# A change to a kernel

A Trainium2 kernel in Tile for eight cores. Each change is traced through the code before it is run; then its result is given, and at the end why.

## The inputs

From the reference program:

~~~python
kernel_name = 'mk_xattn_ffn_d1_seqx_r8_694b48'
~~~

The reference program's inputs, by name, type and shape, before any split over the cores:

~~~text
x: bfloat16 [8, 256, 128]
ctx_2048: bfloat16 [8, 512, 256]
L0_xattn_w_qkv: bfloat16 [384, 128]
L0_xattn_w_proj: bfloat16 [128, 128]
L0_xattn_b_proj: bfloat16 [128]
L0_ffn_conf_w: bfloat16 [8, 128]
L0_ffn_conf_b: bfloat16 [8]
L0_ffn_gate_w: bfloat16 [8, 512, 128]
L0_ffn_up_w: bfloat16 [8, 512, 128]
L0_ffn_down_w: bfloat16 [8, 128, 512]
L0_ffn_wealth: bfloat16 [8]
~~~

## The kernel

This version passes the check below.

~~~python
from concourse import bass, mybir
from concourse.masks import make_identity
F32 = mybir.dt.float32
BF = mybir.dt.bfloat16
ACT = mybir.ActivationFunctionType
ALU = mybir.AluOpType
AX = mybir.AxisListType
ENG = mybir.EngineType
SAFE = 60.0
GROUPS = [list(range(8))]
def input_shard_spec():
    d = ("core_a", "core_b", "hbm")
    return {
        "x": (d, None, None),
        "ctx_2048": (d, None, None),
        "L0_ffn_gate_w": (d, None, None),
        "L0_ffn_up_w": (d, None, None),
        "L0_ffn_down_w": (d, None, None),
    }
def kernel(tc, ins, outs):
    nc = tc.nc
    out = outs[0]
    x, ctx = ins["x"], ins["ctx_2048"]
    NI = 2
    with (
        tc.sbuf_pool(name="const", bufs=1) as cp,
        tc.sbuf_pool(name="work", bufs=3) as wp,
        tc.sbuf_pool(name="pexp", bufs=9) as pp,
        tc.psum_pool(name="psS", bufs=3) as psS,
        tc.psum_pool(name="psA", bufs=2) as psA,
    ):
        x_sb = cp.tile([128, 2, 128], BF, name="x_sb")
        wq_sb = cp.tile([128, 3, 128], BF, name="wq_sb")
        ctx_sb = cp.tile([128, 4, 256], BF, name="ctx_sb")
        nc.sync.dma_start(out=x_sb[:, 0, :], in_=x[0, 0:128, :])
        nc.sync.dma_start(out=wq_sb[:], in_=ins["L0_xattn_w_qkv"][:, :].rearrange("(t p) c -> p t c", p=128))
        nc.sync.dma_start(out=ctx_sb[:], in_=ctx[0].rearrange("(t p) c -> p t c", p=128))
        nc.sync.dma_start(out=x_sb[:, 1, :], in_=x[0, 128:256, :])
        gw_sb = cp.tile([128, 4, 128], BF, name="gw_sb")
        uw_sb = cp.tile([128, 4, 128], BF, name="uw_sb")
        dw_sb = cp.tile([128, 512], BF, name="dw_sb")
        nc.sync.dma_start(out=gw_sb[:], in_=ins["L0_ffn_gate_w"][0].rearrange("(t p) c -> p t c", p=128))
        nc.sync.dma_start(out=uw_sb[:], in_=ins["L0_ffn_up_w"][0].rearrange("(t p) c -> p t c", p=128))
        nc.sync.dma_start(out=dw_sb[:], in_=ins["L0_ffn_down_w"][0])
        wp_sb = cp.tile([128, 128], BF, name="wp_sb")
        nc.sync.dma_start(out=wp_sb[:], in_=ins["L0_xattn_w_proj"][:, :])
        cw_sb = cp.tile([8, 128], BF, name="cw_sb")
        nc.sync.dma_start(out=cw_sb[:], in_=ins["L0_ffn_conf_w"][:, :])
        bp_sb = cp.tile([128, 128], BF, name="bp_sb")
        nc.sync.dma_start(out=bp_sb[:], in_=ins["L0_xattn_b_proj"][:].partition_broadcast(128))
        cb_sb = cp.tile([1, 8], BF, name="cb_sb")
        nc.sync.dma_start(out=cb_sb[:], in_=ins["L0_ffn_conf_b"][:].unsqueeze(0))
        we_sb = cp.tile([128, 8], BF, name="we_sb")
        nc.sync.dma_start(out=we_sb[:], in_=ins["L0_ffn_wealth"][:].partition_broadcast(128))
        with tc.manual_schedule(engines={ENG.PE, ENG.Activation, ENG.DVE, ENG.Pool}):
            ident = cp.tile([128, 128], BF, name="ident")
            msk = cp.tile([128, 16], BF, name="msk")
            warm = cp.tile([128, 512], BF, name="warm")
            epst = cp.tile([128, 1], F32, name="epst")
            ones1 = cp.tile([1, 128], BF, name="ones1")
            hwe = cp.tile([128, 8], F32, name="hwe")
            neghalf = cp.tile([128, 1], F32, name="neghalf")
            vx = cp.tile([128, 6, 16, 9], BF, name="vx")
            iota8 = cp.tile([128, 8], F32, name="iota8")
            okt = cp.tile([16, 2], BF, name="okt")
            aT_fb = cp.tile([128, 256], BF, name="aT_fb")
            nc.vector.memset(warm[:], 0.0)
            nc.vector.memset(epst[:], 1e-5)
            wqm = cp.tile([128, 544], BF, name="wqm")
            nc.vector.memset(wqm[:], 0.0)
            qfull = cp.tile([128, 2, 16, 128], BF, name="qfull")
            nc.vector.memset(qfull[:, 0], 0.0)
            make_identity(nc, ident[:])
            nc.gpsimd.memset(msk[:], 1.0)
            nc.gpsimd.affine_select(out=msk[:], in_=msk[:], pattern=[[-8, 16]], base=0, channel_multiplier=1, compare_op=ALU.is_ge, fill=0.0)
            nc.gpsimd.affine_select(out=msk[:], in_=msk[:], pattern=[[8, 16]], base=7, channel_multiplier=-1, compare_op=ALU.is_ge, fill=0.0)
            nc.gpsimd.memset(neghalf[:], -0.5)
            nc.gpsimd.memset(ones1[:], 1.0)
            nc.gpsimd.memset(vx[:, :, :, 8:9], 1.0)
            nc.gpsimd.iota(iota8[:], pattern=[[1, 8]], base=0, channel_multiplier=0, allow_small_or_imprecise_dtypes=True)
            def ln_first(src):
                st = wp.tile([128, 6], F32, name="st")
                nc.vector.bn_stats(out=st[:], in_=src)
                return st
            def ln_second(st, act=False):
                mv = wp.tile([128, 2], F32, name="mv")
                rs = wp.tile([128, 1], F32, name="rs")
                nc.vector.bn_aggr(out=mv[:], in_=st[:])
                if act:
                    nc.scalar.activation(out=rs[:], in_=mv[:, 1:2], func=ACT.Sqrt, bias=epst[:])
                    nc.vector.reciprocal(out=rs[:], in_=rs[:])
                else:
                    nc.vector.tensor_scalar(out=mv[:, 1:2], in0=mv[:, 1:2], scalar1=1e-5, scalar2=None, op0=ALU.add)
                    nc.gpsimd.tensor_tensor(out=rs[:], in0=mv[:, 1:2], in1=neghalf[:], op=ALU.pow)
                return mv, rs
            def ln_apply(src, dst, mv, rs):
                nc.vector.tensor_scalar(out=dst, in0=src, scalar1=mv[:, 0:1], scalar2=rs[:], op0=ALU.subtract, op1=ALU.mult)
            xn = cp.tile([128, 2, 128], BF, name="xn")
            wqT = cp.tile([128, 3, 128], BF, name="wqT")
            kT = cp.tile([128, 768], BF, name="kT")
            xnT = cp.tile([128, 256], BF, name="xnT")
            qT = cp.tile([128, 256], BF, name="qT")
            qblk = cp.tile([128, 2, 4, 128], BF, name="qblk")
            def warm_up(n):
                ps = psS.tile([128, 2, 512], F32, name="wps", tag="s")
                for i in range(n):
                    nc.tensor.matmul(ps[:, 0, :], warm[:, 0:128], warm[:], start=True, stop=True)
            def xn_transpose(t):
                ps = psA.tile([128, 128], BF, name="pst", tag="a")
                nc.tensor.transpose(ps[:], xn[:, t, :], ident[:])
                nc.vector.tensor_copy(out=xnT[:, t * 128:(t + 1) * 128], in_=ps[:])
            def q_block(t, ps, fills):
                for j in range(4):
                    nc.tensor.matmul(ps(j), wqm[:, j * 128:(j + 1) * 128], xnT[:, t * 128:(t + 1) * 128], start=True, stop=True)
                fills()
            def q_spread(t):
                for hq in range(4):
                    r = slice(hq * 32, hq * 32 + 32)
                    nc.vector.tensor_copy(out=qfull[r, t, hq * 4:hq * 4 + 4, :], in_=qblk[r, t])
            warm_up(6)
            mv0, rs0 = ln_second(ln_first(x_sb[:, 0, :]), True)
            nc.scalar.preload_act_table_set("exp_and_others")
            ps = psS.tile([128, 3, 128], BF, name="pst", tag="s")
            psk = psS.tile([128, 4, 128], BF, name="pst", tag="s")
            for t in range(3):
                nc.tensor.transpose(ps[:, t, :], wq_sb[:, t, :], ident[:])
            for t in range(2):
                nc.tensor.transpose(psk[:, t, :], ctx_sb[:, t, 0:128], ident[:])
            ln_apply(x_sb[:, 0, :], xn[:, 0, :], mv0, rs0)
            nc.vector.tensor_copy(
                out=wqm[:].rearrange("p (j x) -> p j x", x=136)[:, :, 0:128].rearrange("p j (a b) -> p j a b", b=32)[:, :, :, 0:8],
                in_=ps[:, 0, :].rearrange("p (a j d) -> p j a d", j=4, d=8))
            st1 = ln_first(x_sb[:, 1, :])
            xn_transpose(0)
            for t in range(2, 4):
                nc.tensor.transpose(psk[:, t, :], ctx_sb[:, t, 0:128], ident[:])
            nc.scalar.copy(out=kT[:, 0:512], in_=psk[:].rearrange("p a b -> p (a b)"))
            mv1, rs1 = ln_second(st1)
            nc.vector.tensor_copy(out=wqT[:], in_=ps[:])
            psq = [psA.tile([128, 512], F32, name="psq", tag="a") for _ in range(2)]
            def q_fill0():
                for b, e in ((0, nc.vector.tensor_copy), (1, nc.scalar.copy)):
                    e(out=qblk[:, 0, 2 * b:2 * b + 2, :], in_=psq[b][:, 0:256].rearrange("p (j c) -> p j c", c=128))
            q_block(0, lambda j: psq[j // 2][:, (j % 2) * 128:(j % 2) * 128 + 128], q_fill0)
            ln_apply(x_sb[:, 1, :], xn[:, 1, :], mv1, rs1)
            q_spread(0)
            nc.gpsimd.memset(okt[:, 1:2], 1.0)
            nc.gpsimd.memset(qfull[:, 1], 0.0)
            nc.gpsimd.memset(aT_fb[:], 0.0)
            nc.gpsimd.tensor_copy(out=vx[:, 0:4, :, 0:8], in_=ctx_sb[:, :, 128:256].rearrange("p t (h d) -> p t h d", d=8))
            SC = 8 ** -0.5
            x1 = cp.tile([128, 2, 128], F32, name="x1")
            x2 = cp.tile([128, 2, 128], BF, name="x2")
            x2T = cp.tile([128, 256], BF, name="x2T")
            comb = cp.tile([128, 2, 8], F32, name="comb")
            xb = cp.tile([128, 2, 128], F32, name="xb")
            ob = cp.tile([128, 2, 128], BF, name="ob")
            wT = [cp.tile([128, 4, 128], BF, name=f"wT{j}") for j in range(3)]
            wall = [cp.tile([128, 8, 4, 128], BF, name=f"wall{j}") for j in range(3)]
            wpT = cp.tile([128, 128], BF, name="wpT")
            cwT = cp.tile([128, 8], BF, name="cwT")
            sps, pes = {}, {}
            def s_mm(g):
                t, j = divmod(g, 12)
                sps[g] = sp = psS.tile([128, 2, 512], F32, name="sp", tag="s")
                for b in range(2):
                    kt, hq = divmod(2 * j + b, 4)
                    if g < 2:
                        r = slice(hq * 32, hq * 32 + 32)
                        nc.tensor.matmul(sp[:, b, :], kT[r, kt * 128:(kt + 1) * 128], qblk[r, t, :, :].rearrange("p a b -> p (a b)"), start=True, stop=True)
                    else:
                        nc.tensor.matmul(sp[:, b, :], kT[:, kt * 128:(kt + 1) * 128],
                                         qfull[:, t, hq * 4:hq * 4 + 4, :].rearrange("p a b -> p (a b)"), start=True, stop=True)
            def s_exp(g):
                sp = sps.pop(g)
                pes[g] = pe = pp.tile([128, 2, 4, 128], BF, name="pe", tag="pe")
                nc.scalar.activation(out=pe[:].rearrange("p a b c -> p a (b c)"), in_=sp[:], func=ACT.Exp, scale=SC)
            def pv_unit(o, pe, j):
                for b in range(2):
                    u = 2 * j + b
                    kt, hq = u // 4, u % 4
                    for hh in range(4):
                        h = hq * 4 + hh
                        nc.tensor.matmul(o[:, h, :], pe[:, b, hh, :], vx[:, kt, h, :],
                                         start=(u == 0 and hh == 0), stop=(kt == 5), skip_group_check=True)
            def self_x():
                xn_transpose(1)
            def self_kq():
                qk = psA.tile([128, 2, 256], F32, name="qk", tag="a")
                nc.tensor.matmul(qk[:, 0, :], wqT[:, 1, :], xnT[:], start=True, stop=True)
                nc.tensor.matmul(qk[:, 1, :], wqT[:, 0, :], xnT[:], start=True, stop=True)
                nc.vector.tensor_copy(out=kT[:, 512:768], in_=qk[:, 0, :])
                nc.vector.tensor_copy(out=qT[:], in_=qk[:, 1, :])
            def self_q1():
                psq = psA.tile([128, 4, 128], F32, name="psq", tag="a")
                q_block(1, lambda j: psq[:, j, :], lambda: nc.vector.tensor_copy(out=qblk[:, 1], in_=psq[:]))
            def self_v():
                vs = psA.tile([128, 2, 128], F32, name="vs", tag="a")
                for t in range(2):
                    nc.tensor.matmul(vs[:, t, :], xnT[:, t * 128:(t + 1) * 128], wqT[:, 2, :], start=True, stop=True)
                nc.vector.tensor_copy(out=vx[:, 4:6, :, 0:8], in_=vs[:].rearrange("p t (h d) -> p t h d", d=8))
            def wtrans(j):
                srcw = (gw_sb, uw_sb, dw_sb)[j]
                ps = psA.tile([128, 4, 128], BF, name="pst", tag="a")
                for t in range(4):
                    s = srcw[:, t, :] if j < 2 else srcw[:, t * 128:(t + 1) * 128]
                    nc.tensor.transpose(ps[:, t, :], s, ident[:])
                nc.vector.tensor_copy(out=wT[j][:], in_=ps[:])
            def wgather():
                with tc.collective(replica_groups=GROUPS, shared_outs=[w[:] for w in wall], sems=3) as cc:
                    for j in range(3):
                        cc.remote_dma_broadcast_einops(
                            wall[j][:].rearrange("p r a b -> p r (a b)"), wT[j][:].rearrange("p a b -> p (a b)"), remote_sem=cc.sems[j], repeat="R p f -> S p R f")
                    for j in range(3):
                        cc.wait_inc(cc.sems[j], 16, acquire=[wall[j][:]])
            def small_trans():
                ps = psA.tile([128, 2, 128], BF, name="pst", tag="a")
                nc.tensor.transpose(ps[:, 0, :], wp_sb[:], ident[:])
                nc.tensor.transpose(ps[:, 1, 0:8], cw_sb[:], ident[0:8, 0:8])
                nc.vector.tensor_copy(out=wpT[:], in_=ps[:, 0, :])
                nc.vector.tensor_copy(out=cwT[:], in_=ps[:, 1, 0:8])
                nc.gpsimd.tensor_scalar(out=hwe[:], in0=we_sb[:], scalar1=0.5, scalar2=None, op0=ALU.mult)
                for t in range(2):
                    nc.gpsimd.tensor_tensor(out=xb[:, t, :], in0=x_sb[:, t, :], in1=bp_sb[:], op=ALU.add)
            def chain(t, o):
                S = {}
                def d0():
                    rd = wp.tile([128, 16], F32, name="rd")
                    nc.vector.reciprocal(out=rd[:], in_=o[:, :, 8])
                    S["a"] = a = wp.tile([128, 16, 8], BF, name="a")
                    nc.vector.tensor_tensor(out=a[:], in0=o[:, :, 0:8], in1=rd[:].unsqueeze(2).to_broadcast([128, 16, 8]), op=ALU.mult)
                def p1():
                    ps = psA.tile([128, 128], BF, name="pst", tag="a")
                    nc.tensor.transpose(ps[:], S["a"][:].rearrange("p h d -> p (h d)"), ident[:])
                    S["aT"] = aT = wp.tile([128, 128], BF, name="aT")
                    nc.vector.tensor_copy(out=aT[:], in_=ps[:])
                def p2a():
                    pj = psA.tile([128, 128], F32, name="pj", tag="a")
                    nc.tensor.matmul(pj[:], aT_fb[:, t * 128:(t + 1) * 128], wpT[:], start=True, stop=False)
                    nc.tensor.matmul(pj[:], S["aT"][:], wpT[:], start=False, stop=True)
                    nc.vector.tensor_tensor(out=x1[:, t, :], in0=pj[:], in1=xb[:, t, :], op=ALU.add)
                def p2b():
                    S["mv"], S["rs"] = ln_second(ln_first(x1[:, t, :]))
                def p2c():
                    ln_apply(x1[:, t, :], x2[:, t, :], S["mv"], S["rs"])
                def p3():
                    ps = psA.tile([128, 128], BF, name="pst", tag="a")
                    nc.tensor.transpose(ps[:], x2[:, t, :], ident[:])
                    nc.vector.tensor_copy(out=x2T[:, t * 128:(t + 1) * 128], in_=ps[:])
                def p4():
                    S["lg"] = lg = psA.tile([128, 8], F32, name="lg", tag="a")
                    nc.tensor.matmul(lg[:], ones1[:], cb_sb[:], start=True, stop=False)
                    nc.tensor.matmul(lg[:], x2T[:, t * 128:(t + 1) * 128], cwT[:], start=False, stop=True)
                def p5():
                    S["z"] = z = wp.tile([128, 8], F32, name="z")
                    nc.scalar.activation(out=z[:], in_=S["lg"][:], func=ACT.Tanh, scale=0.5)
                def p6a():
                    z = S["z"]
                    nc.vector.scalar_tensor_tensor(out=z[:], in0=z[:], scalar=1.0, in1=hwe[:], op0=ALU.add, op1=ALU.mult)
                    S["m8"] = m8 = wp.tile([128, 8], F32, name="m8")
                    nc.vector.max(out=m8[:], in_=z[:])
                def p6b():
                    z, m8 = S["z"], S["m8"]
                    S["dl"] = dl = wp.tile([128, 1], F32, name="dl")
                    nc.vector.tensor_tensor(out=dl[:], in0=m8[:, 0:1], in1=m8[:, 1:2], op=ALU.subtract)
                    i8 = wp.tile([128, 8], mybir.dt.uint32, name="i8")
                    nc.vector.max_index(i8[:], m8[:], z[:])
                    idf = wp.tile([128, 2], F32, name="idf")
                    nc.gpsimd.tensor_copy(out=idf[:], in_=i8[:, 0:2])
                    hot = [wp.tile([128, 8], F32, name=f"hot{i}") for i in range(2)]
                    for i in range(2):
                        nc.gpsimd.tensor_scalar(out=hot[i][:], in0=iota8[:], scalar1=idf[:, i:i + 1], scalar2=0.5, op0=ALU.is_equal, op1=ALU.mult)
                    S["sum"] = sm = wp.tile([128, 8], F32, name="sm")
                    S["dif"] = df = wp.tile([128, 8], F32, name="df")
                    nc.gpsimd.tensor_tensor(out=df[:], in0=hot[0][:], in1=hot[1][:], op=ALU.subtract)
                    nc.gpsimd.tensor_tensor(out=sm[:], in0=hot[0][:], in1=hot[1][:], op=ALU.add)
                def p7a():
                    nc.scalar.activation(out=S["dl"][:], in_=S["dl"][:], func=ACT.Tanh, scale=0.5)
                def p7b():
                    nc.vector.scalar_tensor_tensor(out=comb[:, t, :], in0=S["dif"][:], scalar=S["dl"][:], in1=S["sum"][:], op0=ALU.mult, op1=ALU.add)
                return dict(d0=d0, p1=p1, p2a=p2a, p2b=p2b, p2c=p2c, p3=p3, p4=p4, p5=p5, p6a=p6a, p6b=p6b, p7a=p7a, p7b=p7b)
            def f_gu(t, e):
                gu = psS.tile([128, 2, 4, 128], F32, name="gu", tag="s")
                for half in range(2):
                    for c in range(4):
                        nc.tensor.matmul(gu[:, half, c, :], wall[half][:, e, c, :], x2T[:, t * 128:(t + 1) * 128], start=True, stop=True)
                return gu
            F = {}
            def f_gu_(u):
                F[u] = {"gu": f_gu(*u)}
            def f_silu(u, tanh=False):
                F[u]["sil"] = sil = wp.tile([128, 4, 128], BF, name="sil")
                if tanh:
                    nc.scalar.activation(out=sil[:], in_=F[u]["gu"][:, 0], func=ACT.Tanh, scale=0.5)
                else:
                    nc.scalar.activation(out=sil[:], in_=F[u]["gu"][:, 0], func=ACT.Silu)
            def f_mul(u, tanh=False):
                gu, sil = F[u]["gu"], F[u]["sil"]
                F[u]["hh"] = hh = wp.tile([128, 4, 128], BF, name="hh")
                if tanh:
                    th = wp.tile([128, 4, 128], BF, name="th")
                    nc.vector.scalar_tensor_tensor(out=th[:], in0=sil[:], scalar=1.0, in1=gu[:, 0], op0=ALU.add, op1=ALU.mult)
                    nc.vector.scalar_tensor_tensor(out=hh[:], in0=gu[:, 1], scalar=0.5, in1=th[:], op0=ALU.mult, op1=ALU.mult)
                else:
                    nc.vector.tensor_tensor(out=hh[:], in0=gu[:, 1], in1=sil[:], op=ALU.mult)
            def f_down(u):
                t, e = u
                F[u]["dn"] = dn = psA.tile([128, 128], F32, name="dn", tag="a")
                for c in range(4):
                    nc.tensor.matmul(dn[:], F[u]["hh"][:, c, :], wall[2][:, e, c, :], start=(c == 0), stop=(c == 3))
            def f_acc(u):
                t, e = u
                dn = F.pop(u)["dn"]
                if e < 6:
                    sc = wp.tile([128, 128], F32, name="sc")
                    if t == 1 or e >= NI:
                        nc.scalar.activation(out=sc[:], in_=dn[:], func=ACT.Copy, scale=comb[:, t, e:e + 1])
                    else:
                        nc.vector.tensor_scalar(out=sc[:], in0=dn[:], scalar1=comb[:, t, e:e + 1], scalar2=None, op0=ALU.mult)
                    nc.gpsimd.tensor_tensor(out=x1[:, t, :], in0=sc[:], in1=x1[:, t, :], op=ALU.add)
                else:
                    nc.vector.scalar_tensor_tensor(
                        out=(x1 if e < 7 else ob)[:, t, :], in0=dn[:], scalar=comb[:, t, e:e + 1], in1=x1[:, t, :], op0=ALU.mult, op1=ALU.add)
            every = cp.tile([128, 2, 8, 128], BF, name="every")
            def send(t):
                with tc.collective(replica_groups=GROUPS, shared_outs=[every[:, t]], sems=1) as cc:
                    cc.remote_dma_broadcast_einops(every[:, t], ob[:, t, :], remote_sem=cc.sems[0], repeat="R p f -> S p R f")
                    cc.wait_inc(cc.sems[0], 16, acquire=[every[:, t]])
                nc.sync.dma_start(out=out[:, t * 128:(t + 1) * 128, :].rearrange("b p c -> p b c"), in_=every[:, t])
            sq = cp.tile([128, 1024], BF, name="sq")
            nmax = cp.tile([16, 4], F32, name="nmax")
            flag = cp.tile([1, 1], mybir.dt.int32, name="flag")
            af = cp.tile([128, 2, 16, 8], BF, name="af")
            def sq_ctx():
                nc.vector.tensor_tensor(out=sq[:, 0:512], in0=kT[:, 0:512], in1=kT[:, 0:512], op=ALU.mult)
            def sq_self():
                nc.vector.tensor_tensor(out=sq[:, 512:768], in0=kT[:, 512:768], in1=kT[:, 512:768], op=ALU.mult)
                nc.vector.tensor_tensor(out=sq[:, 768:1024], in0=qT[:], in1=qT[:], op=ALU.mult)
            def norm_ctx():
                pn = psA.tile([16, 512], F32, name="pn", tag="a")
                nc.tensor.matmul(pn[:], msk[:], sq[:, 0:512], start=True, stop=True)
                nc.vector.tensor_reduce(out=nmax[:, 0:1], in_=pn[:], axis=AX.X, op=ALU.max)
            def norm_self():
                pn = psA.tile([16, 2, 256], F32, name="pn", tag="a")
                nc.tensor.matmul(pn[:].rearrange("p a b -> p (a b)"), msk[:], sq[:, 512:1024], start=True, stop=True)
                nc.vector.tensor_reduce(out=nmax[:, 1:3], in_=pn[:], axis=AX.X, op=ALU.max)
                nc.vector.scalar_tensor_tensor(out=nmax[:, 3:4], in0=nmax[:, 0:1], scalar=nmax[:, 1:2], in1=nmax[:, 2:3], op0=ALU.max, op1=ALU.mult)
                nc.vector.tensor_scalar(out=okt[:, 0:1], in0=nmax[:, 3:4], scalar1=8.0 * SAFE * SAFE, scalar2=None, op0=ALU.is_le)
            pfs = {}
            def norm_count():
                pfs[0] = pf = psA.tile([1, 1], F32, name="pf", tag="a")
                nc.tensor.matmul(pf[:], okt[:, 0:1], okt[:, 1:2], start=True, stop=True)
            def norm_flag():
                nc.vector.tensor_scalar(out=flag[:], in0=pfs[0][:], scalar1=15.5, scalar2=None, op0=ALU.is_lt)
            def true_max_attention():
                for t in range(2):
                    with tc.For_i(0, 16) as h:
                        ql_t = wp.tile([128, 128], BF, name="ql")
                        nc.vector.tensor_tensor(out=ql_t[:], in0=qT[:, t * 128:(t + 1) * 128], in1=msk[:, bass.ds(h, 1)].to_broadcast([128, 128]), op=ALU.mult)
                        ql = ql_t[:]
                        sp = psS.tile([128, 2, 512], F32, name="sp", tag="s")
                        sf = sp[:].rearrange("p a b -> p (a b)")
                        nc.tensor.matmul(sf[:, 0:512], ql, kT[:, 0:512], start=True, stop=True)
                        nc.tensor.matmul(sf[:, 512:768], ql, kT[:, 512:768], start=True, stop=True)
                        nm = wp.tile([128, 1], F32, name="nm")
                        nc.vector.tensor_reduce(out=nm[:], in_=sf[:, 0:768], axis=AX.X, op=ALU.max)
                        nc.vector.tensor_scalar(out=nm[:], in0=nm[:], scalar1=-SC, scalar2=None, op0=ALU.mult)
                        pq = wp.tile([128, 768], BF, name="pq")
                        nc.scalar.activation(out=pq[:], in_=sf[:, 0:768], func=ACT.Exp, scale=SC, bias=nm[:])
                        pt = psA.tile([128, 6, 128], BF, name="pt", tag="a")
                        for kt in range(6):
                            nc.tensor.transpose(pt[:, kt, :], pq[:, kt * 128:(kt + 1) * 128], ident[:])
                        pT = wp.tile([128, 6, 128], BF, name="pT")
                        nc.vector.tensor_copy(out=pT[:], in_=pt[:])
                        of = sf[:, 768:777]
                        for kt in range(6):
                            nc.tensor.matmul(of, pT[:, kt, :], vx[:, kt, bass.ds(h, 1), :].rearrange("p a b -> p (a b)"), start=(kt == 0), stop=(kt == 5))
                        rf = wp.tile([128, 1], F32, name="rf")
                        nc.vector.reciprocal(out=rf[:], in_=of[:, 8:9])
                        nc.vector.tensor_scalar(out=af[:, t, bass.ds(h, 1), :].rearrange("p a b -> p (a b)"), in0=of[:, 0:8], scalar1=rf[:], scalar2=None, op0=ALU.mult)
                    pt = psA.tile([128, 128], BF, name="pt", tag="a")
                    nc.tensor.transpose(pt[:], af[:, t].rearrange("p h d -> p (h d)"), ident[:])
                    nc.vector.tensor_copy(out=aT_fb[:, t * 128:(t + 1) * 128], in_=pt[:])
                nc.vector.memset(kT[:], 0.0)
                nc.vector.memset(qfull[:], 0.0)
                nc.vector.memset(vx[:, :, :, 0:8], 0.0)
                for pe in pes.values():
                    nc.vector.memset(pe[:], 1.0)
                for o in O.values():
                    nc.vector.memset(o[:], 0.0)
                for sp in sps.values():
                    nc.vector.memset(sp[:], 0.0)
            def do_if():
                fv = nc.values_load(flag[0:1, 0:1], min_val=0, max_val=1, skip_runtime_bounds_check_because="only whether it is zero is used")
                with tc.If(fv, preferred_fallthrough_block=False):
                    true_max_attention()
            O = {}
            def pv(g):
                t, j = divmod(g, 12)
                if j == 0:
                    O[t] = psA.tile([128, 16, 9], F32, name="o", tag="a")
                pv_unit(O[t], pes.pop(g), j)
            C = {}
            def ch(t, n):
                def f():
                    if t not in C:
                        C[t] = chain(t, O[t])
                    C[t][n]()
                return f
            def fn(f, *a):
                return lambda: f(*a)
            us = [(0, e) for e in range(8)]
            items = {
                0: [],
                1: [self_kq],
                2: [fn(wtrans, 1), self_v],
                3: [fn(wtrans, 2), wgather, sq_ctx],
                4: [sq_self, norm_ctx],
                5: [norm_self, fn(pv, 0), fn(pv, 1)],
                6: [fn(pv, 2), fn(pv, 3), norm_count, norm_flag],
                7: [self_q1, fn(q_spread, 1), fn(pv, 4)],
                8: [fn(pv, 5), fn(pv, 6)],
                9: [do_if, fn(pv, 7)],
                10: [fn(pv, 8), fn(pv, 9)],
                11: [small_trans, fn(pv, 10)],
                12: [fn(pv, 11), ch(0, "d0")],
                13: [ch(0, "p1"), fn(pv, 12)],
                14: [ch(0, "p2a"), ch(0, "p2b"), fn(pv, 13)],
                15: [ch(0, "p2c"), fn(pv, 14)],
                16: [fn(pv, 15)],
                17: [ch(0, "p3"), fn(pv, 16)],
                18: [ch(0, "p4"), fn(f_gu_, us[0]), fn(pv, 17)],
                19: [ch(0, "p5"), ch(0, "p6a"), ch(0, "p6b"), fn(pv, 18)],
                20: [fn(f_silu, us[0], True), fn(f_mul, us[0], True), fn(pv, 19)],
                21: [ch(0, "p7a"), ch(0, "p7b"), fn(pv, 20), fn(f_gu_, us[1])],
                22: [fn(f_down, us[0]), fn(f_acc, us[0]), fn(pv, 21)],
                23: [fn(f_silu, us[1], True), fn(f_mul, us[1], True), fn(pv, 22), fn(f_gu_, us[2]), fn(pv, 23), fn(f_down, us[1])],
            }
            s_mm(0)
            s_mm(1)
            wtrans(0)
            self_x()
            for g in range(24):
                s_exp(g)
                if g + 2 < 24:
                    s_mm(g + 2)
                for f in items[g]:
                    f()
            units = [(0, e) for e in range(NI, 8)] + [(1, e) for e in range(8)]
            n = len(units)
            ch(1, "d0")()
            f_acc(us[1])
            f_silu(units[0])
            f_gu_(units[1])
            ch(1, "p1")()
            f_gu_(units[2])
            ch(1, "p2a")()
            act = {4: "p5", 6: "p7a"}
            dve = {0: ["p2b"], 1: ["p2c"], 4: ["p6a"], 5: ["p6b"], 6: ["p7b"]}
            pe = {2: "p3", 3: "p4"}
            for k in range(n + 1):
                if k in act:
                    ch(1, act[k])()
                if k + 1 < n:
                    f_silu(units[k + 1])
                if k < n:
                    f_mul(units[k])
                for c in dve.get(k, ()):
                    ch(1, c)()
                if k >= 1:
                    f_down(units[k - 1])
                if k in pe:
                    ch(1, pe[k])()
                if k >= 1:
                    f_acc(units[k - 1])
                    if units[k - 1][1] == 7:
                        send(units[k - 1][0])
                    if k + 2 < n:
                        f_gu_(units[k + 2])
~~~

## The check

Each version is built for the chip and then run in the instruction-level simulator with its race detector on. The run must end, and the outputs must be finite and agree with the reference within bounds. A version can fail by a data race, a semaphore race, a deadlock, NaN or inf, wrong values, a read of memory that it has not written, or a refusal by the build. The simulator fills memory that was never written with NaN and refuses most reads of bytes that still belong to an earlier tile. Tile gives a tile its slot at its first write; tiles of one tag take their slots in the order in which the code first writes them, while other ready work may be reordered; a deadlock over slots is found when the kernel is built.

## Change 1, to the kernel above

~~~diff
--- before.py
+++ after.py
@@ -191,9 +191,10 @@
                 nc.tensor.matmul(qk[:, 1, :], wqT[:, 0, :], xnT[:], start=True, stop=True)
                 nc.vector.tensor_copy(out=kT[:, 512:768], in_=qk[:, 0, :])
                 nc.vector.tensor_copy(out=qT[:], in_=qk[:, 1, :])
+            q_late = []
             def self_q1():
                 psq = psA.tile([128, 4, 128], F32, name="psq", tag="a")
-                q_block(1, lambda j: psq[:, j, :], lambda: nc.vector.tensor_copy(out=qblk[:, 1], in_=psq[:]))
+                q_block(1, lambda j: psq[:, j, :], lambda: q_late.append(lambda: nc.vector.tensor_copy(out=qblk[:, 1], in_=psq[:])))
             def self_v():
                 vs = psA.tile([128, 2, 128], F32, name="vs", tag="a")
                 for t in range(2):
@@ -294,14 +295,16 @@
                     nc.scalar.activation(out=sil[:], in_=F[u]["gu"][:, 0], func=ACT.Tanh, scale=0.5)
                 else:
                     nc.scalar.activation(out=sil[:], in_=F[u]["gu"][:, 0], func=ACT.Silu)
-            def f_mul(u, tanh=False):
+            def f_mul(u, tanh=False, part=(0, 1)):
                 gu, sil = F[u]["gu"], F[u]["sil"]
-                F[u]["hh"] = hh = wp.tile([128, 4, 128], BF, name="hh")
-                if tanh:
-                    th = wp.tile([128, 4, 128], BF, name="th")
+                if tanh and 0 in part:
+                    F[u]["th"] = th = wp.tile([128, 4, 128], BF, name="th")
                     nc.vector.scalar_tensor_tensor(out=th[:], in0=sil[:], scalar=1.0, in1=gu[:, 0], op0=ALU.add, op1=ALU.mult)
-                    nc.vector.scalar_tensor_tensor(out=hh[:], in0=gu[:, 1], scalar=0.5, in1=th[:], op0=ALU.mult, op1=ALU.mult)
-                else:
+                if tanh and 1 in part:
+                    F[u]["hh"] = hh = wp.tile([128, 4, 128], BF, name="hh")
+                    nc.vector.scalar_tensor_tensor(out=hh[:], in0=gu[:, 1], scalar=0.5, in1=F[u]["th"][:], op0=ALU.mult, op1=ALU.mult)
+                if not tanh:
+                    F[u]["hh"] = hh = wp.tile([128, 4, 128], BF, name="hh")
                     nc.vector.tensor_tensor(out=hh[:], in0=gu[:, 1], in1=sil[:], op=ALU.mult)
             def f_down(u):
                 t, e = u
@@ -418,9 +421,9 @@
                 4: [sq_self, norm_ctx],
                 5: [norm_self, fn(pv, 0), fn(pv, 1)],
                 6: [fn(pv, 2), fn(pv, 3), norm_count, norm_flag],
-                7: [self_q1, fn(q_spread, 1), fn(pv, 4)],
-                8: [fn(pv, 5), fn(pv, 6)],
-                9: [do_if, fn(pv, 7)],
+                7: [self_q1, fn(pv, 4)],
+                8: [do_if, lambda: q_late.pop()(), fn(q_spread, 1), fn(pv, 5)],
+                9: [fn(pv, 6), fn(pv, 7)],
                 10: [fn(pv, 8), fn(pv, 9)],
                 11: [small_trans, fn(pv, 10)],
                 12: [fn(pv, 11), ch(0, "d0")],
@@ -430,11 +433,11 @@
                 16: [fn(pv, 15)],
                 17: [ch(0, "p3"), fn(pv, 16)],
                 18: [ch(0, "p4"), fn(f_gu_, us[0]), fn(pv, 17)],
-                19: [ch(0, "p5"), ch(0, "p6a"), ch(0, "p6b"), fn(pv, 18)],
-                20: [fn(f_silu, us[0], True), fn(f_mul, us[0], True), fn(pv, 19)],
-                21: [ch(0, "p7a"), ch(0, "p7b"), fn(pv, 20), fn(f_gu_, us[1])],
-                22: [fn(f_down, us[0]), fn(f_acc, us[0]), fn(pv, 21)],
-                23: [fn(f_silu, us[1], True), fn(f_mul, us[1], True), fn(pv, 22), fn(f_gu_, us[2]), fn(pv, 23), fn(f_down, us[1])],
+                19: [ch(0, "p5"), fn(f_silu, us[0], True), ch(0, "p6a"), ch(0, "p6b"), fn(f_mul, us[0], True), fn(pv, 18)],
+                20: [fn(pv, 19)],
+                21: [ch(0, "p7a"), ch(0, "p7b"), fn(f_gu_, us[1]), fn(pv, 20)],
+                22: [fn(f_silu, us[1], True), fn(f_mul, us[1], True), fn(f_down, us[0]), fn(f_acc, us[0]), fn(pv, 21)],
+                23: [fn(pv, 22), fn(f_gu_, us[2]), fn(pv, 23)],
             }
             s_mm(0)
             s_mm(1)
@@ -448,13 +451,16 @@
                     f()
             units = [(0, e) for e in range(NI, 8)] + [(1, e) for e in range(8)]
             n = len(units)
+            f_silu(units[0], True)
             ch(1, "d0")()
-            f_acc(us[1])
-            f_silu(units[0])
             f_gu_(units[1])
+            f_mul(units[0], True, (0,))
+            f_down(us[1])
             ch(1, "p1")()
             f_gu_(units[2])
+            f_mul(units[0], True, (1,))
             ch(1, "p2a")()
+            f_acc(us[1])
             act = {4: "p5", 6: "p7a"}
             dve = {0: ["p2b"], 1: ["p2c"], 4: ["p6a"], 5: ["p6b"], 6: ["p7b"]}
             pe = {2: "p3", 3: "p4"}
@@ -463,7 +469,7 @@
                     ch(1, act[k])()
                 if k + 1 < n:
                     f_silu(units[k + 1])
-                if k < n:
+                if 0 < k < n:
                     f_mul(units[k])
                 for c in dve.get(k, ()):
                     ch(1, c)()
~~~

### Trace

**Step 1. The hunks.**
- `self_q1`: the copy of `psq` (pool psA, tag "a", `[128,4,128]` F32, 2 KiB, one bank) into `qblk[:, 1]` becomes a closure in `q_late`.
- `f_mul`: gains `part`; `th` is kept in `F[u]["th"]`, and `hh` is created in the second part. Pool `wp`, bufs 3.
- Items 7 to 9: `do_if` moves from 9 to the head of 8; the deferred copy and `q_spread(1)` follow it; `pv(6)` moves to 9.
- Items 19 to 23: silu and mul of us[0] move to 19, those of us[1] to 22; `f_down(us[1])` leaves item 23.
- Tail: silu of units[0] uses Tanh, its mul is split in two, and `f_down(us[1])` and `f_acc(us[1])` move.
- Loop: `0 < k < n` skips the mul at k=0.

**Step 2. The closure: does it exist when popped, and does it read the right tile?**
`q_block(1, ...)` issues four matmuls into `psq[:, j, :]`, then calls `fills()`, which appends the copy. Item 7 runs `self_q1`; item 8 runs `q_late.pop()()`. One append and one pop, and the closure binds the local `psq` of that call. `q_spread(1)` comes right after and reads `qblk[r, 1]`. The first reader of `qfull[:, 1]` is `s_mm(12)`, issued at g=10, two items later. The data order is sound.

**Step 3. Values if the fallback is taken: does writing `qfull[:, 1]` after the If undo it?**
The fallback runs `nc.vector.memset(kT[:], 0.0)` and `nc.vector.memset(qfull[:], 0.0)`. Afterwards `q_spread(1)` puts real queries back into `qfull[:, 1]`. The scores are still `kT` times `qfull`, and `kT` is zero, so every score is 0 and exp gives 1. `vx[:, :, :, 0:8]` is zero while column 8 stays 1, so the ordinary numerator is 0 over a nonzero denominator, and `aT_fb` carries the answer. The pending tiles at item 8 are sps 9 and 10 (exp 8 has popped 8, `s_mm(10)` has been issued) and pes 5 to 8, and all are overwritten by the memsets. The flag is written in item 6, before the read. No value fault comes from this.

**Step 4. PSUM slots of psA around the moved If.**
The declaration is `tc.psum_pool(name="psA", bufs=2)`, and every tile uses tag "a". By hand from item 4:
- Item 4: `pn` of `norm_ctx`, released after its reduce.
- Item 5: `pn` of `norm_self`, released after its reduce; then `pv(0)` has j=0 and creates `O[0]`. It takes a slot, say A.
- Item 6: `pf` takes B; `norm_flag` reads it and B is released.
- Item 7: `psq` is first written by the matmuls in `q_block` and takes B. `pv(4)` adds to `O[0]` in A.
- Item 8: `do_if` comes first. Within `true_max_attention` stands `pt = psA.tile([128, 6, 128], BF, name="pt", tag="a")`, first written by `nc.tensor.transpose(pt[:, kt, :], ...)`.

Question: which slot can `pt` take? A holds `O[0]`, which is touched inside the If itself (`nc.vector.memset(o[:], 0.0)`) and by `pv(5)` onwards. B holds `psq`, whose only reader is the deferred copy, issued after `do_if` in the same item list. Both slots are occupied.

**Step 5. Could B be released earlier by reordering?**
The release of `psq` depends on all its accessors, the copy to `qblk[:, 1]` included. That copy is a `nc.vector` instruction, traced after the If, and DVE is among the engines of `tc.manual_schedule(engines={ENG.PE, ENG.Activation, ENG.DVE, ENG.Pool})`. An If is scheduled as one unit, with nothing outside interleaved into it, so the copy cannot slip in between the If's start and `pt`. For it to precede the If, DVE's written order would have to be broken. The If's instructions on PE and DVE need a slot for `pt`; the slot comes only after the copy; the copy comes only after the If. That is a cycle, independent of whether the flag is zero at run time, since slots are assigned when the kernel is built.

**Step 6. Did the earlier layout close this?**
Before, item 7 ran `self_q1` with the copy directly in `fills()`, and item 9 ran `do_if`. At that point `psq` had its last read behind it and B was free, with only `O[0]` live; `pt` of each loop trip and the final `pt` cycled through B. So one free psA slot at the If is precisely what the passing order supplied and the new order takes away.

**Step 7. psS inside the If.**
`psS` has 3 bufs. At item 8 sps 9 and 10 hold two, and slot 8 is released by exp 8, so `sp` in the fallback gets the third. No second blockage arises there.

**Step 8. Items 18 to 23.**
At item 18 sp 19, sp 20 and gu of us[0] fill psS. `s_mm(21)` at g=19 follows exp 19, which frees one. Item 19 ends the reads of us[0]'s gu. At item 21 the new gu of us[1] stands beside sp 22 and 23, with the third slot available. At item 23 exp 23 is already issued and us[1]'s gu was read in item 22, so us[2] fits. In psA, `lg` is read by `p5` in item 19, and `dn` of us[0] is taken and consumed in item 22 beside `O[1]`. `comb` for t=0 is written in item 21, before `f_acc(us[0])`.

**Step 9. The tail.**
`ch(1, "d0")` releases `O[1]`. `f_down(us[1])` takes one psA slot until `f_acc(us[1])`; p1's `pst` takes the other and is copied to `aT`; p2a's `pj` reuses that and is read at once. This fits in 2. The gu tiles of units 0, 1 and 2 fill the three psS slots. `hh` of units[0] is made in part `(1,)` from `F[u]["th"]`, written in part `(0,)`; at k=0 the mul is skipped and at k=1 `f_down(units[0])` finds `hh`. The Tanh form gives 0.5·up·(1+tanh(g/2))·g, equal to silu times up. The operands are of the same kinds as before: each vector instruction in `f_mul` has one PSUM tensor input, as the Trainium skill's page "PSUM — Partial Sum Buffer" requires.

**Step 10. Weighing.**
The tail and the `f_mul` split hold. The fault is the live range of `psq` stretched across an If whose body needs a psA slot while `O[0]` owns the other. It is certain on the written schedule and is met during the build, before any simulated value exists. The forecast is a slot deadlock between `pt` inside the fallback and the deferred copy of `psq`.

Verdict before the run: it deadlocks (chance of passing: 4 in 100).

### Result

The version deadlocked.

~~~text
concourse.bass_interp.DeadlockException: Deadlock detected!
Tile pt_422 (needed by I-399, BassTileConditionalBlock from kernel.py::398) is waiting for a slot of tag 'a' of pool 'psA' (bufs=2); all of that tag's slots are held by o_328, psq_374.
If the tiles on a line above must be live at the same time, raise bufs= for their tag or give some of them another tag.
Core 0, ins I-496, InstTensorCopy from kernel.py::197 deadlocked waiting for instruction I-399, BassTileConditionalBlock from kernel.py::398 to start in instruction I-496
Core 0, ins I-497, InstTensorCopy from kernel.py::119 deadlocked waiting for instruction I-496, InstTensorCopy from kernel.py::197 to complete in instruction I-497
Core 0, ins I-497, InstTensorCopy from kernel.py::119 deadlocked waiting for instruction I-487, InstMemset from kernel.py::388 to complete in instruction I-497
Core 0, ins I-498, InstTensorCopy from kernel.py::119 deadlocked waiting for instruction I-496, InstTensorCopy from kernel.py::197 to complete in instruction I-498
Core 0, ins I-498, InstTensorCopy from kernel.py::119 deadlocked waiting for instruction I-487, InstMemset from kernel.py::388 to complete in instruction I-498
Core 0, ins I-498, InstTensorCopy from kernel.py::119 deadlocked waiting for instruction I-497, InstTensorCopy from kernel.py::119 to start in instruction I-498
Core 0, ins I-499, InstTensorCopy from kernel.py::119 deadlocked waiting for instruction I-498, InstTensorCopy from kernel.py::119 to start in instruction I-499
Core 0, ins I-500, InstTensorCopy from kernel.py::119 deadlocked waiting for instruct
~~~

## Trying a fix

Steps 4 and 5 found it: pt_422, needed by the If I-399, lacks a psA slot while o_328 and psq_374 hold both; I-496, the deferred copy that frees psq_374, waits for I-399. With `self_q1` left in item 7, the copy must precede do_if; q_spread(1) may stay behind.

~~~diff
--- before.py
+++ after.py
@@ -423,5 +423,5 @@
                 6: [fn(pv, 2), fn(pv, 3), norm_count, norm_flag],
                 7: [self_q1, fn(pv, 4)],
-                8: [do_if, lambda: q_late.pop()(), fn(q_spread, 1), fn(pv, 5)],
+                8: [lambda: q_late.pop()(), do_if, fn(q_spread, 1), fn(pv, 5)],
                 9: [fn(pv, 6), fn(pv, 7)],
                 10: [fn(pv, 8), fn(pv, 9)],
~~~

With the copy ahead of the If, psq has its last read before the body asks for pt, so one psA slot is free beside O[0], and each later pt can reuse it. The copy needs only item 7's matmuls. psS holds sps 9 and 10 and has one slot for the fallback. q_spread(1) reads qblk, which the fallback leaves alone. The remaining risk is a second fault in the rearranged items 19 to 23 or the tail; their slot counts fit on paper. Chance of passing: 90 in 100.

The patched version passed the check.

The run confirms that copying `psq` ahead of `do_if` cures the deadlock, and that the items 19 to 23 and the tail pass together with it; neither was tested alone, and the patched version was not run on a chip. It gives up placing that copy behind the If; `do_if` stays in item 8 and `q_spread(1)` stays after it. By the same count, listing `self_q1` itself after `do_if` and ahead of the copy would also leave a slot free at the If.

## Why change 1 failed

Rule: the slots that an If's body needs must come free without any instruction that is ordered behind the If. It follows from the If being scheduled as one unit. Here it binds because `psA` has `bufs=2`, with `O[0]` in one slot, and because the vector engine is in the `manual_schedule` set, so the copy keeps its place behind the If. Before the change, `self_q1` copied `psq` at once in item 7, so one slot was free at `do_if` in item 9.

The build stops at this cycle whatever `flag` would hold.

On a chip. The build stops while the instructions are being ordered, so no program exists and nothing reaches a chip.

The trace in hindsight. The forecast of the trace was right. Steps 4 and 5 decided it and hold: step 4 counts `O[0]` and `psq` against `bufs=2`, and step 5 closes the cycle.

The patched version keeps the `f_mul` split, the new items 19 to 23 and the tail, so its run bears out for the simulator that the slots of steps 8 and 9 suffice. Step 3's values for a taken fallback are not shown by the run, since no printed line tells which arm was executed.

To carry over. When a change delays the last read of a pool tile past an If, count the slots of that tag held across the If against what the If's body needs. The body must get its slots at build time even if the branch would not be taken.
